# A change to a kernel

A Trainium2 kernel in raw Bass. Each change is traced through the code before it is run; then its result is given, and at the end why.

## The inputs

From the reference program:

~~~python
kernel_name = 'mk_perceiver_d1_seqx_r4_138c11'
~~~

The reference program's inputs, by name, type and shape:

~~~text
x: float32 [32, 64, 256]
ctx_1024: float32 [32, 1601, 256]
L0_xattn_Wq: float32 [256, 256]
L0_xattn_bq: float32 [256]
L0_xattn_Wk: float32 [256, 256]
L0_xattn_bk: float32 [256]
L0_xattn_Wv: float32 [256, 256]
L0_xattn_bv: float32 [256]
L0_xattn_Wp: float32 [256, 256]
L0_xattn_bp: float32 [256]
L0_attn_attn_circuit_params: float32 [16, 16]
L0_attn_ffn_circuit_params: float32 [16]
L0_attn_w1: float32 [1024, 16]
L0_attn_b1: float32 [1024]
L0_attn_w2: float32 [256, 1024]
L0_attn_b2: float32 [256]
L0_attn_gamma1: float32 [256]
L0_attn_beta1: float32 [256]
L0_attn_gamma2: float32 [256]
L0_attn_beta2: float32 [256]
L0_ffn_sg: float32 [704, 256]
L0_ffn_su: float32 [704, 256]
L0_ffn_sd: float32 [256, 704]
L0_ffn_rg: float32 [7, 704, 256]
L0_ffn_ru: float32 [7, 704, 256]
L0_ffn_rd: float32 [7, 256, 704]
L0_ffn_wr: float32 [7, 256]
L0_ffn_rb: float32 [7]
~~~

## The kernel

This version passes the check below. Parts that the changes do not touch are left out, as marked.

~~~python
import numpy as np
from contextlib import ExitStack
import concourse.bass as bass
from concourse import mybir
F32 = mybir.dt.float32
F32R = mybir.dt.float32r
ALU = mybir.AluOpType
ACT = mybir.ActivationFunctionType
AX = mybir.AxisListType
P = 128
B, SQ, D = 32, 64, 256
SK = 1601
H, HD = 16, 16
NC = D // P
PAIRS = H // 2
KG = 401
QK = 4
KT = 13
W = KT * 32
SKP = QK * W
TILES_A_STEP = 2
NT = B * SQ // P
NH = NC * B
KSTEPS = NC * QK
VSTEPS = -(-KT // TILES_A_STEP)
# ... lines 26 to 32 stand in the diff
HALF = PAIRS // NC
RING, TURNED = 5, 6
OWN, DIAG, EXTRA, KEPT, ONES = slice(0, 2), slice(2, 34), slice(34, 35), slice(35, 36), slice(36, 68)
SCALE = float(HD) ** 0.5
EPS = 1e-5
FF = 1024
FC = FF // P
E, EI = 7, 704
EC = -(-EI // P)
NEXP = E + 1
TOK = B * SQ
GT = 4
NG = NT // GT
BR = 256
BJ = BR // P
TOPK = 2
NBLK = (TOPK * TOK + E * (BR - 1)) // BR
HEAD = TOK // BR // 2
NALL = NBLK + 2 * HEAD
SLOTS = NBLK * BJ
PLACES = (1 + TOPK * NT) * P
ASIDE = 528
COMBINED_IN = {NALL - 3: range(0, 4), NALL - 2: range(4, 9), NALL - 1: range(9, NT)}
TWO_PI_PARTS = (6.28125, 2.0 * np.pi - 6.28125)
ROUND = 12582912.0
def quads(h):
    return ((1, 0), (1, 1), (0, 0), (0, 1)) if h % 3 == 1 else ((0, 0), (0, 1), (1, 0), (1, 1))
def turned_slot(h, i):
    return (i, (4, 5, 0, 1)[i], 2 + i)[h % 3]
def steps_in(h):
    n = h // 2
# ... lines 64 to 72 stand in the diff
        self.eng, self.sem, self.n = eng, sem, 0
    def __call__(self, ins):
        self.n += 1
        ins.then_inc(self.sem, 1)
        return self.n
    def wait(self, n=None):
        self.eng.wait_ge(self.sem, self.n if n is None else n)
def attention_and_circuit(nc, ctxT, x, wq, bq, wk, bk, wv, bv, wp, rows, ident, marks, x1_scr, x1_mv, x1_by, x1_rs, x1_ex, w1, b1, w2, wr, rb, rows_scr,
                          wgu, wd, tri, counts):
    with ExitStack() as ctx:
        sb = lambda n, s, d=F32: ctx.enter_context(nc.sbuf_tensor(n, s, d))
        ps = lambda n, s: ctx.enter_context(nc.psum_tensor(n, s, F32))
        sem = lambda n: ctx.enter_context(nc.semaphore(n))
        with ExitStack() as circuit:
            sbc = lambda n, s, d=F32: circuit.enter_context(nc.sbuf_tensor(n, s, d))
            psc = lambda n, s: circuit.enter_context(nc.psum_tensor(n, s, F32))
# ... lines 89 to 108 left out
        keys = sb("a_keys", [P, NC, QK * KG])
        v_even = sb("a_v0", [P, KT, D])
        q_all, q_own = sb("a_q", [P, NC, TOK]), sb("a_qown", [P, 2, NC, 2, SQ])
        probs = sb("a_probs", [P, RING, HALF, W])
        pT = sb("a_pT", [P, TURNED, HALF, W])
        v_odd = sb("a_v1", [P, KT, D])
# ... lines 115 to 126 left out
        wp_sb = sb("a_wp", [P, NC, D])
# ... lines 128 to 131 left out
        nmax, lowest, bias = sb("a_nmax", [P, 2, 2 * HALF]), sb("a_low", [2 * HALF, 2, 32]), sb("a_bias", [P, 4, 2 * HALF])
        esum, extra, sums = sb("a_esum", [P, 2, HALF, 4]), sb("a_ex", [P, HALF]), sb("a_sums", [P, 2, HALF, 4])
        sums_in = sb("a_sin", [P, HALF, 4, 32])
        scale_T, o_part = sb("a_sT", [P, 2 * SQ]), sb("a_op", [P, 2, SQ])
        oT = sb("a_oT", [P, NC, P])
        x_t = sb("a_x", [P, D])
        x_stats = sb("a_xst", [P, 6])
        ps_s, ps_k0, ps_m, ps_o, ps_k1 = ps("a_pss", [P, HALF, 512]), ps("a_psk", [P, 512]), ps("a_psm", [P, 512]), ps("a_pso", [P, 512]), ps("a_psl", [P, 512])
        step_bank = lambda at: ps_k1 if at % 2 else ps_k0
# ... lines 141 to 149 left out
        kv_filled, kv_copied = sem("a_kvf"), sem("a_kvc")
        s_filled, max_ready, max_turned, max_reduced, max_spread, bias_ready = (
            sem("a_sf"), sem("a_mr"), sem("a_mt"), sem("a_mre"), sem("a_ms"), sem("a_br"))
        exp_done, extra_ready, sums_ready, sums_spread, turned = sem("a_ed"), sem("a_er"), sem("a_sur"), sem("a_sus"), sem("a_tu")
        o_filled, sums_filled, sum_inverse, o_scaled_done, o_normed = sem("a_of"), sem("a_suf"), sem("a_sui"), sem("a_od"), sem("a_on")
        y_filled, x1_biased, x1_ready, x1_summed, x1_free = sem("a_yf"), sem("a_xb"), sem("a_x1r"), sem("a_x1s"), sem("a_x1f")
# ... lines 156 to 183 left out
        PE_ORDER = order(
            "weigh.0 project.0 turn_q.0 expand.0 expand.1 expand.2 expand.3 expand.4 expand.5 expand.6 expand.7 contract.0 turn_q.1 expand.8 "
# ... lines 186 to 200 left out
        ANGLES_IN = {(NH - 2, 1): (0, 1), (NH - 2, 2): (2,), (NH - 2, 3): (3,), (NH - 1, 1): (4,), (NH - 1, 2): (5,)}
# ... lines 202 to 205 left out
        row_bank = lambda i: (ps_k0[:], ps_m[:], ps_o[:], ps_k1[:])[i % 4]
        @block.sync
        def _(sp):
# ... lines 209 to 215 left out
            load_x(1, slice(GT, 2 * GT))
            load_x(2, slice(2 * GT, NT))
            sp.dma_start(w_raw[:, 0], wk).then_inc(w_loaded, 16)
            sp.dma_start(w_raw[:, 1], wv).then_inc(w_loaded, 16)
            sp.dma_start(first_ctx[:, 0], ctxT[0]).then_inc(first_loaded, 16)
            for dst, src in ((bk_sb[:], bk), (bv_sb[:], bv), (wp_sb[:], wp), (bp_sb[:], rows[:, 0])):
                sp.dma_start(dst, src).then_inc(const_loaded, 16)
            sp.wait_ge(first_loaded, 16)
            sp.dma_start(first_ctx[:, 1], ctxT[1]).then_inc(first_loaded, 16)
            sp.wait_ge(q_filled, NC * NG)
            def period(h):
                n, k = h // 2, h % 2
                t = h // 4 - 1
                if h % 4 == 0 and t >= 0:
                    sp.wait_ge(x1_free, 16 * t + 1)
                    sp.dma_start(x_t[:], x[t]).then_inc(x_loaded, 16)
# ... lines 232 to 238 stand in the diff
                period(h)
            sp.wait_ge(kv_filled, STEPS * B)
            for dst, src in ((row[:], rows), (id_sb[:], ident), (b1_sb[:], b1), (w2_sb[:], w2), (wr_sb[:], wr), (rb_sb[:], rb)):
                sp.dma_start(dst, src).then_inc(loaded, 16)
# ... lines 243 to 249 stand in the diff
            sp.wait_ge(o_filled, 2 * B)
            for dst, src in ahead:
                sp.dma_start(dst, src).then_inc(stored, 16)
            sp.wait_ge(zeroed, HEADS_ZERO)
            sp.dma_start(rows_scr[0:P, :], heads[:, NT - 1, :]).then_inc(zero_stored, 16)
            for g in range(len(GROUPS)):
                sp.wait_ge(centred[3], g + 1)
                t0, n = GROUPS[g]
                for k in range(TOPK):
                    r0 = (1 + k * NT + t0) * P
                    sp.dma_start(rows_scr[r0:r0 + n * P, :].rearrange("(t p) d -> p t d", p=P), a[:, tiles(g), :]).then_inc(stored, 16)
            sp.wait_ge(stored, 16 * (len(ahead) + TOPK * len(GROUPS)))
        @block.gpsimd
        def _(pool):
            def ctx_high(n, k, src):
                nc.gpsimd.tensor_tensor(out=tick[:], in0=tick[:], in1=tick[:], op=ALU.mult).then_inc(ticked, 1)
                nc.gpsimd.tensor_copy(c_hi[:, n % 2, k], src).then_inc(ctx_hi_done, 1)
            def ctx_low(n, k, src):
                pool.wait_ge(ctx_hi_done, NC * (n - 1) + k + 1)
                for q in range(QK):
                    cols = slice(q * W, (q + 1) * W)
                    last = nc.gpsimd.tensor_tensor(out=c_lo[:, n % 2, k, cols], in0=src[:, cols], in1=c_hi[:, n % 2, k, cols].bitcast(F32), op=ALU.subtract)
                last.then_inc(ctx_split, 1)
# ... lines 273 to 279 stand in the diff
                at = HALF * h + i
                e, r = quads(h)[i]
                pool.wait_ge(exp_done, HALF * (at + 1))
                if at > 0:
                    pool.wait_ge(sums_ready, at)
                nc.gpsimd.tensor_scalar(extra[:], probs[:, at % RING, :, KG - 1], mark[:, EXTRA], None, ALU.mult).then_inc(extra_ready, 1)
                pool.wait_ge(extra_ready, at + 1)
                nc.gpsimd.tensor_tensor(out=sums[:, h % 2, :, 2 * e + r], in0=esum[:, h % 2, :, 2 * e + r], in1=extra[:], op=ALU.subtract).then_inc(sums_ready, 1)
            def spread_sums(h):
                pool.wait_ge(sums_ready, HALF * (h + 1))
                if h > 0:
                    pool.wait_ge(sums_filled, h)
                nc.gpsimd.tensor_tensor(out=sums_in[:].rearrange("p j q b -> p (j q) b"),
                                        in0=sums[:, h % 2].rearrange("p j q -> p (j q)").unsqueeze(2).to_broadcast([P, 4 * HALF, 32]),
                                        in1=mark[:, DIAG].unsqueeze(1).to_broadcast([P, 4 * HALF, 32]), op=ALU.mult).then_inc(sums_spread, 1)
            nc.gpsimd.memset(rows_expo[:], -0.5).then_inc(cleared, 1)
# ... lines 296 to 310 left out
            def period(h):
                n, k = h // 2, h % 2
                less_extra(h, 0)
                if n + 2 < B:
                    if k == 0:
                        pool.wait_ge(kv_filled, STEPS * (n + 1))
# ... lines 317 to 326 left out
            for h in range(NH - 4):
# ... lines 328 to 343 left out
            pool.wait_ge(kv_filled, STEPS * (B - 1))
            for i in range(len(GROUPS) - 1):
                pool.dma_start(x1[:, tiles(i), :], x1_scr[tiles(i)].rearrange("t p d -> p t d")).then_inc(x1_loaded[i], 16)
            period(NH - 4)
            angles_by(0, slice(0, NT - 2))
            period(NH - 3)
            less_extra(NH - 2, 0)
            less_extra(NH - 2, 1)
            pool.wait_ge(kv_filled, STEPS * B)
            nc.gpsimd.memset(expo[:], -0.5).then_inc(expo_set, 1)
            for i in range(0, NT // 2, 4):
                nc.gpsimd.memset(heads[:, i:i + 4, :], 0.0).then_inc(zeroed, 1)
            less_extra(NH - 2, 2)
            for i in range(NT // 2, NT, 4):
                nc.gpsimd.memset(heads[:, i:i + 4, :], 0.0).then_inc(zeroed, 1)
            less_extra(NH - 2, 3)
            spread_sums(NH - 2)
            less_extra(NH - 1, 0)
            pool.wait_ge(by_set, 6)
            pool.wait_ge(x1_loaded[group_of[KNOWN_IN // 2]], 16)
            pool.wait_ge(centred[0], KNOWN_IN // 2)
            for i in range(KNOWN_IN, NT - 2):
# ... lines 366 to 372 stand in the diff
            less_extra(NH - 1, 3)
            spread_sums(NH - 1)
            pool.wait_ge(turned, HALF * NH)
            nc.gpsimd.memset(w1_sb[:].bitcast(F32), 0.0).then_inc(zeroed, 1)
            nc.gpsimd.memset(q_heads[:], 0.0).then_inc(zeroed, 1)
            nc.gpsimd.memset(qc[:, :, 0], 0.0).then_inc(zeroed, 1)
            nc.gpsimd.memset(qT[:].bitcast(F32), 0.0).then_inc(zeroed, 1)
            pool.wait_ge(loaded, 16 * 7)
            pool.wait_ge(zeroed, W1_ZERO)
            nc.gpsimd.tensor_copy(w1_sb[0:3 * HD, :], w1_raw).then_inc(w1_split, 1)
            pool.wait_ge(w1_split, 1)
            nc.gpsimd.tensor_tensor(out=w1_sb[2 * HD:3 * HD, :], in0=w1_raw[2 * HD:, :], in1=w1_sb[2 * HD:3 * HD, :].bitcast(F32), op=ALU.subtract).then_inc(w1_split, 1)
            pool.wait_ge(w1_split, 2)
            pool.wait_ge(expo_set, 2)
            for stage, g in POOL_ORDER:
                if stage == "by":
                    angles_by(1, slice(NT - 2, NT))
                    continue
                n = int(stage[-1])
                pool.wait_ge(var_done[n], g + 1)
# ... lines 393 to 404 stand in the diff
                                         accum_out=esum[:, h % 2, j, 2 * e + r:2 * e + r + 1]).then_inc(exp_done, 1)
            def copy_bias(group):
                act.wait_ge(max_spread, group + 1)
                nc.scalar.copy(bias[:, group % 4, :], ps_m[:, P:P + 2 * HALF]).then_inc(bias_ready, 1)
            def copy_steps(steps):
                for n, s in steps:
                    at = STEPS * n + s
                    act.wait_ge(kv_filled, at + 1)
                    kind, *of = order_of(n)[s]
# ... lines 414 to 420 stand in the diff
                        if n > 1:
                            act.wait_ge(o_filled, NC * (n - 1))
                        if t < KT - 1:
                            nc.scalar.copy(v_of(n)[:, t:t + 2, :], step_bank(at)[:].rearrange("p (t d) -> p t d", t=2)).then_inc(kv_copied, 1)
                        else:
                            nc.scalar.activation(v_of(n)[:, t, :], step_bank(at)[:, 0:D], ACT.Identity, scale=mark[:, KEPT]).then_inc(kv_copied, 1)
            def copy_rows(g):
                for k in range(NC):
                    i = NC * g + k
                    act.wait_ge(q_rows_filled, i + 1)
                    nc.scalar.copy(rowsT[:, k, tokens(g)], row_bank(i)).then_inc(q_rows_copied, 1)
            def queries(g):
                act.wait_ge(wq_loaded, 64)
                for m in range(NC):
                    i = NC * g + m
                    act.wait_ge(q_filled, i + 1)
                    nc.scalar.activation(q_all[:, m, tokens(g)], ps_s[:, i % 4, :], ACT.Identity, bias=bq_sb[:, m:m + 1]).then_inc(q_ready_all, 1)
            def angles(i):
# ... lines 439 to 441 left out
                if 2 * i + 1 >= KNOWN_IN:
                    act.wait_ge(kv_filled, STEPS * B)
# ... lines 444 to 447 left out
                act.wait_ge(first_loaded, 16)
                nc.scalar.copy(c_hi[:, 0, k], first_ctx[:, 0, k, :]).then_inc(ctx0_hi_done, 1)
            act.wait_ge(cleared, 1)
            nc.scalar.activation(esum[:, 0, 0, 0:1], rows_expo[:, 0:1], ACT.Exp).then_inc(cleared, 1)
            copy_rows(0)
            act.wait_ge(w_loaded, 32)
            nc.scalar.copy(w_hi[:], w_raw).then_inc(w_hi_done, 1)
            copy_rows(1)
            queries(0)
            copy_rows(2)
            first_high(0)
            queries(1)
            copy_rows(3)
            first_high(1)
            queries(2)
# ... lines 463 to 491 stand in the diff
            act.wait_ge(kv_filled, STEPS * B)
            def centre(g, n, out, src):
                act.wait_ge(scale_set[n], g + 1)
                if n == 1 and sum(GROUPS[g]) > NT // 2:
                    act.wait_ge(w1_split, 2)
                cols = slice(HD if n == 1 and g < Q_FIRST else 0, D)
                for i in each(g):
                    last = nc.scalar.activation(out[:, i, cols], src[:, i, cols], ACT.Identity, bias=shift[:, i:i + 1], scale=rstd[:, i:i + 1])
                last.then_inc(centred[n], 1)
            for stage, g in ACT_ORDER:
                f = lambda z: flat(z, g)
                if stage == "table":
                    nc.scalar.activation(first_sin[:], x1_ex[:, 0:1], ACT.Sin)
                elif stage == "centre_q":
                    act.wait_ge(scale_set[1], g + 1)
# ... lines 507 to 534 left out
                elif stage == "relu":
                    i, j, g = g, g % FC, g // FC
                    n = GROUPS[g][1]
                    if j == 0 and g == 0:
                        act.wait_ge(o_filled, 2 * B)
                    if j == 0 and g == 1:
                        act.wait_ge(x1_summed, 2 * NT)
                    if j == 0 and g > 1:
                        act.wait_ge(f_filled, units_to(g - 2))
                    act.wait_ge(h_filled, i + 1)
                    nc.scalar.activation(hT[:, g % 2, j, 0:n * P], ps_h[:, i % 2, 0:n * P], ACT.Relu, bias=b1_sb[:, j:j + 1]).then_inc(h_copied, 1)
                elif stage == "centre2":
                    centre(g, 2, a, c)
                elif stage == "centre3":
                    centre(g, 3, a, x1)
                elif stage == "copy_x":
                    act.wait_ge(xt_filled, g + 1)
                    if g > 3:
                        act.wait_ge(l_filled, g - 3)
                    nc.scalar.copy(xT[:, g % 4].rearrange("p k d -> p (k d)"), ps_x[:, g % 2, :]).then_inc(xt_copied, 1)
        @block.vector
        def _(dve):
# ... lines 557 to 563 stand in the diff
                elif at == 2:
# ... lines 565 to 570 stand in the diff
                dve.wait_ge(max_turned, group + 1)
                nc.vector.tensor_reduce(lowest[:, group % 2, :], ps_m[0:2 * HALF, 0:P].rearrange("u (g b) -> u b g", g=QK), AX.X, ALU.min).then_inc(max_reduced, 1)
            def turn(h, i):
                at = HALF * h + i
                dve.wait_ge(exp_done, HALF * (at + 1))
                if i >= 2 and h > 0:
                    dve.wait_ge(o_filled, h)
                nc.vector.transpose(pT[:, turned_slot(h, i)].rearrange("p j k -> p (j k)"), probs[:, at % RING].rearrange("p j k -> p (j k)")).then_inc(turned, 1)
            def normalise(h):
                n, m = h // 2, h % 2
                dve.wait_ge(o_filled, h + 1)
                dve.wait_ge(sums_filled, h + 1)
                if h > 0:
                    dve.wait_ge(o_normed, h)
                nc.vector.reciprocal(scale_T[:], ps_o[:, P:2 * P]).then_inc(sum_inverse, 1)
                dve.wait_ge(sum_inverse, h + 1)
                for e in range(2):
                    cols = slice(SQ * e, SQ * (e + 1))
                    nc.vector.scalar_tensor_tensor(out=o_part[:, e, :], in0=ps_o[:, cols], scalar=mark[:, e:e + 1], in1=scale_T[:, cols],
                                                   op0=ALU.mult, op1=ALU.mult).then_inc(o_scaled_done, 1)
                dve.wait_ge(o_scaled_done, 2 * h + 2)
                b = n % 2
                nc.vector.scalar_tensor_tensor(out=oT[:, m, SQ * b:SQ * (b + 1)], in0=o_part[:, 0, :], scalar=bv_sb[:, m:m + 1],
                                               in1=o_part[:, 1, :], op0=ALU.add, op1=ALU.add).then_inc(o_normed, 1)
            def residual(t):
                dve.wait_ge(x_loaded, 16 * (t + 1))
# ... lines 597 to 603 stand in the diff
                nc.vector.bn_aggr(out=x1_mv[:, t, :], in_=x_stats[:]).then_inc(x1_summed, 1)
            def row_sums(g):
                dve.wait_ge(x_all_loaded[min(g, 2)], 16)
                for t in range(GT * g, GT * (g + 1)):
                    nc.vector.bn_stats(out=rows_stats[:, t, :], in_=x_sb[:, t, :]).then_inc(stat_done, 1)
                for t in range(GT * g, GT * (g + 1)):
                    dve.wait_ge(stat_done, t + 1)
                    nc.vector.bn_aggr(out=rows_mv[:, t, :], in_=rows_stats[:, t, :]).then_inc(aggr_done, 1)
                dve.wait_ge(aggr_done, GT * (g + 1))
                span = slice(GT * g, GT * (g + 1))
                nc.vector.tensor_scalar(rows_vare[:, span], rows_mv[:, span, 1], EPS, None, ALU.add).then_inc(rows_var_done, 1)
            def normalise_rows(g):
                dve.wait_ge(pow_done, g + 1)
                for t in range(GT * g, GT * (g + 1)):
                    nc.vector.tensor_scalar(x_sb[:, t, :], x_sb[:, t, :], rows_mv[:, t, 0:1], rows_rstd[:, t:t + 1],
                                            ALU.subtract, ALU.mult).then_inc(norm_done, 1)
# ... lines 620 to 630 left out
            row_sums(0)
            nc.vector.memset(x_t[:], 0.0).then_inc(x1_free, 1)
            normalise_rows(0)
            row_sums(1)
            normalise_rows(1)
            row_sums(2)
            normalise_rows(2)
            row_sums(3)
            normalise_rows(3)
            dve.wait_ge(w_hi_done, 1)
            nc.vector.tensor_tensor(w_lo[:], w_raw, w_hi[:].bitcast(F32), ALU.subtract).then_inc(w_split, 1)
            first_low(0)
            first_low(1)
            dve.wait_ge(wq_loaded, 64)
            dve.wait_ge(const_loaded, 16 * CONSTS)
            def period(h):
# ... lines 647 to 664 stand in the diff
                period(h)
            ch = Chain(dve, dv)
            affine_done = {}
            def v(ins):
                ch(ins)
                ch.wait()
            def sums(g, n, src):
                for i in each(g):
                    ch(nc.vector.bn_stats(out=stats[:, i, :], in_=src[:, i, :]))
                ch.wait()
                for i in each(g):
                    ch(nc.vector.bn_aggr(out=mv[:, i, :], in_=stats[:, i, :]))
                ch.wait()
                nc.vector.tensor_scalar(vare[:, tiles(g)], mv[:, tiles(g), 1], EPS, None, ALU.add).then_inc(var_done[n], 1)
            def shift_of(g, n):
                dve.wait_ge(rstd_done[n], g + 1)
# ... lines 681 to 684 left out
            for stage, g in DVE_ORDER:
                f = lambda z: flat(z, g)
                if stage == "norms":
                    normalise(NH - 1)
# ... lines 689 to 694 left out
                elif stage == "rows":
                    dve.wait_ge(loaded, 16 * 7)
                    dve.wait_ge(sums_ready, HALF * NH)
# ... lines 698 to 749 left out
        def _(pe):
# ... lines 751 to 754 left out
            def step(n, s):
                at = STEPS * n + s
                if at > 1:
                    pe.wait_ge(kv_copied, at - 1)
                if s == 0 and n > 0:
                    pe.wait_ge(ctx_split, NC * n)
                bank, slot = step_bank(at), n % 2
                kind, *of = order_of(n)[s]
                if kind == "k":
                    m, q = of
                    for k in range(NC):
                        mm = three(bank[:, 0:W], [w[:, 0, k, m * P:(m + 1) * P] for w in (w_hi, w_lo)],
                                   [c[:, slot, k].rearrange("p (t g a) -> p g t a", g=QK, a=32)[:, q] for c in (c_hi, c_lo)], k == 0, k == NC - 1)
                else:
                    for t in range(of[0], min(of[0] + TILES_A_STEP, KT)):
                        for k in range(NC):
                            mm = three(bank[:, (t % 2) * D:(t % 2 + 1) * D], [c[:, slot, k, P * t:P * (t + 1)] for c in (c_hi, c_lo)], [w[:, 1, k, :] for w in (w_hi, w_lo)], k == 0, k == NC - 1)
                mm.then_inc(kv_filled, 1)
            def scores(h, i):
                n, m = h // 2, h % 2
                at = HALF * h + i
                e, r = quads(h)[i]
                if i == 0:
# ... lines 778 to 792 stand in the diff
                    pe.wait_ge(bias_ready, group)
                nc.tensor.transpose(ps_m[0:2 * HALF, 0:P], nmax[:, group % 2, :], a_id_sb[:]).then_inc(max_turned, 1)
            def spread_max(group):
                pe.wait_ge(max_reduced, group + 1)
# ... lines 797 to 809 stand in the diff
                        if h % 3 == 1:
                            moving = pT[:].rearrange("p (e r) j k -> p e r j k", r=2)[:, 0:3:2, :, j, cols]
                        else:
# ... lines 813 to 828 stand in the diff
                for k in range(NC):
                    i = g * NC + k
                    if i >= 4:
                        pe.wait_ge(q_rows_copied, i - 3)
                    for j in range(GT):
                        mm = nc.tensor.transpose(row_bank(i)[:, j * P:(j + 1) * P], x_sb[:, GT * g + j, k * P:(k + 1) * P], a_id_sb[:])
                    mm.then_inc(q_rows_filled, 1)
            def project_in(g):
                pe.wait_ge(q_rows_copied, NC * (g + 1))
                for m in range(NC):
                    i = g * NC + m
                    if i >= 4:
                        pe.wait_ge(q_ready_all, i - 3)
                    for k in range(NC):
                        mm = nc.tensor.matmul(ps_s[:, i % 4, :], wq_sb[:, k, m * P:(m + 1) * P],
                                              rowsT[:, k, tokens(g)], start=(k == 0), stop=(k == NC - 1))
                    mm.then_inc(q_filled, 1)
            pe.wait_ge(wq_loaded, 64)
            turn_rows(0)
            project_in(0)
            turn_rows(1)
            turn_rows(2)
            project_in(1)
            turn_rows(3)
            project_in(2)
            project_in(3)
            pe.wait_ge(w_split, 1)
            pe.wait_ge(ctx0_split, NC)
            pe.wait_ge(cleared, 3)
            for s in range(FIRST_STEPS):
                step(0, s)
# ... lines 860 to 895 stand in the diff
                for _ in range(n):
# ... lines 897 to 903 stand in the diff
                    project_out(NT - 1)
                elif stage == "turn_q":
                    t0, n = GROUPS[g]
                    if g == 0:
                        pe.wait_ge(loaded, 16 * 7)
                    pe.wait_ge(q_ready, g + 1)
                    if g > 0:
                        pe.wait_ge(qt_copied, g)
                    for j in range(n):
                        mm = nc.tensor.transpose(ps_q[:, j * P:(j + 1) * P], qt[:, t0 + j].rearrange("p s d -> p (s d)").bitcast(F32), id_sb[:])
                    mm.then_inc(qt_filled, 1)
                elif stage == "expand":
                    i, j, g = g, g % FC, g // FC
                    t0, n = GROUPS[g]
                    if g == 0:
# ... lines 919 to 925 left out
                elif stage == "contract":
                    at = group_of[g]
                    if g % 2 == 0 or group_of[g - 1] != at:
                        pe.wait_ge(h_copied, FC * (at + 1))
                    if g > 1:
                        pe.wait_ge(f_added, g - 1)
                    for j in range(2):
                        n = 2 * g + j - GROUPS[at][0]
                        for m in range(FC):
                            mm = nc.tensor.matmul(ps_f[:, g % 2, j * D:(j + 1) * D], hT[:, at % 2, m, n * P:(n + 1) * P], w2_sb[:, m, :],
                                                  start=(m == 0), stop=(m == FC - 1))
                    mm.then_inc(f_filled, 1)
                elif stage == "turn_x":
# ... lines 939 to 944 left out
                    for j in range(2):
                        for k in range(NC):
                            mm = nc.tensor.transpose(ps_x[:, g % 2, (NC * j + k) * P:(NC * j + k + 1) * P], a[:, 2 * g + j, k * P:(k + 1) * P], id_sb[:])
                    mm.then_inc(xt_filled, 1)
                elif stage == "logits":
                    pe.wait_ge(xt_copied, g + 1)
                    for j in range(2):
                        i = 2 * g + j
                        for k in range(NC):
                            mm = nc.tensor.matmul(ps_l[:, i * E:(i + 1) * E], xT[:, g % 4, NC * j + k, :], wr_sb[:, k, :], start=(k == 0), stop=(k == NC - 1))
                    mm.then_inc(l_filled, 1)
    return x1, id_sb, gu_raw, d_raw, tri_sb, cnt_sb, lg
def experts(nc, out_stored, rows_scr, ys_scr, wgu, wd, acc, id_sb, gu_raw, d_raw, tri_sb, cnt_sb, lg, out):
    with ExitStack() as ctx:
        sb = lambda n, s, d=F32: ctx.enter_context(nc.sbuf_tensor(n, s, d))
        ps = lambda n, s: ctx.enter_context(nc.psum_tensor(n, s, F32))
        sem = lambda n: ctx.enter_context(nc.semaphore(n))
# ... lines 962 to 1338 left out
        def _(pe):
# ... lines 1340 to 1343 left out
            def turn_rows(b, s):
# ... lines 1345 to 1352 left out
                for k in range(NC):
                    for j in range(BJ):
                        mm = nc.tensor.transpose(ps_x[:, s, k * BR + j * P:k * BR + (j + 1) * P], xb[:, s, j, k * P:(k + 1) * P], id_sb[:])
                mm.then_inc(x_filled, 1)
            def gate_up(b, s, c):
# ... lines 1358 to 1361 left out
                for half in range(2 if c < EC - 1 else 1):
                    cols = slice((2 * c + half) * P, (2 * c + half + 1) * P)
                    for k in range(NC):
                        mm = three(bank[:, half * BR:(half + 1) * BR], [z[:, w, k, cols] for z in (gu_hi, gu_lo)],
                                   [z[:, s, k, :] for z in (x_hi, x_lo)], k == 0, k == NC - 1)
                mm.then_inc(gu_filled, 1)
# ... lines 1368 to 1371 left out
            def down(b, s):
# ... lines 1373 to 1380 left out
                for j in range(BJ):
                    for c in range(EC):
# ... lines 1383 to 1387 left out
                        else:
                            nc.tensor.matmul(out, h_hi[:, s, c, rows], d_lo[:, w, c, :], start=False, stop=False)
                            mm = nc.tensor.matmul(out, h_hi[:, s, c, rows], d_hi[:, w, c, :], start=False, stop=True)
                mm.then_inc(y_filled, 1)
# ... lines 1392 to 1409 left out
            def rank_sums():
                pe.wait_ge(taken_ready, 1)
                for i, within in enumerate((tri_sb, one_sb)):
                    mm = nc.tensor.matmul(ps_y[:, 0, i * D:i * D + NT * E], within[:], taken[:].rearrange("p e t -> p (e t)"), start=True, stop=True)
                mm.then_inc(ranks_filled, 1)
            def fill_table():
                pe.wait_ge(low_hot_ready, 4)
                pe.wait_ge(value_ready, 1)
                for c in range(KT2):
                    mm = nc.tensor.matmul(ps_x[:, 1, 0:2 * SLOTS], low_hot[:, c, :], values[:, c, :], start=(c == 0), stop=(c == KT2 - 1))
                mm.then_inc(table_filled, 1)
# ... lines 1421 to 1435 left out
def kernel(**inputs):
# ... lines 1437 to 1442 left out
    ctx = np.concatenate([ctx[:, :SK - 1].reshape(B, QK, KG - 1, D), np.broadcast_to(ctx[:, None, SK - 1:], (B, QK, 1, D))], axis=2)
    ctx = np.pad(ctx, ((0, 0), (0, 0), (0, W - KG), (0, 0))).reshape(B, QK, KT, 32, D).transpose(0, 2, 1, 3, 4).reshape(B, SKP, D)
    at = np.arange(P)
# ... lines 1446 to 1454 left out
    data = {
# ... lines 1456 to 1471 left out
        "marks": np.concatenate([(at // HD % 2)[:, None] == np.arange(2), (at % 32)[:, None] == np.arange(32), (at >= 32)[:, None],
                                 ((at % 32 < 16) | (at == 16))[:, None], np.ones((P, 32))], axis=1).astype(np.float32),
# ... lines 1474 to 1483 left out
~~~

## The check

Each version is built for the chip and then run in the instruction-level simulator with its race detector on. The run must end, and the outputs must be finite and agree with the reference within bounds. A version can fail by a data race, a semaphore race, a deadlock, NaN or inf, wrong values, a read of memory that it has not written, or a refusal by the build. The simulator fills memory that was never written with NaN and refuses most reads of bytes that still belong to an earlier tile.

## Change 1, to the kernel above

~~~diff
--- before.py
+++ after.py
@@ -26,7 +26,8 @@
 STEPS = KSTEPS + VSTEPS
 K = lambda m, q: ("k", m, q)
 V = lambda t: ("v", t)
-STEP_ORDER = [K(0, 0), K(0, 1), V(0), K(0, 2), V(2), K(0, 3), V(4), K(1, 0), V(6), K(1, 1), V(8), K(1, 2), V(10), K(1, 3), V(12)]
+STEP_ORDER = [K(0, 0), K(0, 1), K(0, 2), K(0, 3), V(0), V(2), K(1, 0), V(4), K(1, 1), K(1, 2), K(1, 3), V(6), V(8), V(10), V(12)]
+FIRST_TILES = 8
 FIRST_ORDER = [K(0, 0), K(0, 1), K(0, 2), K(0, 3), K(1, 0), K(1, 1), V(0), K(1, 2), K(1, 3), V(2), V(4), V(6), V(8), V(10), V(12)]
 FIRST_STEPS = QK
 order_of = lambda n: STEP_ORDER if n else FIRST_ORDER
@@ -64,9 +65,9 @@
     if h < 0:
         plan = [[(0, 4), (0, 5), (0, 6)], [(0, 7), (0, 8), (0, 9)], [(0, 10), (0, 11), (0, 12)], [(0, 13), (0, 14), (1, 0)]]
     elif h % 2 == 0:
-        plan = [[(n + 1, 1), (n + 1, 2)], [(n + 1, 3), (n + 1, 4)], [(n + 1, 5), (n + 1, 6)], [(n + 1, 7), (n + 1, 8)]]
+        plan = [[(n + 1, 1)], [(n + 1, 2), (n + 1, 3)], [(n + 1, 4), (n + 1, 5)], [(n + 1, 6), (n + 1, 7), (n + 1, 8)]]
     else:
-        plan = [[(n + 1, 9), (n + 1, 10)], [(n + 1, 11), (n + 1, 12)], [(n + 1, 13), (n + 1, 14)], [(n + 2, 0)]]
+        plan = [[(n + 1, 9)], [(n + 1, 10), (n + 1, 11)], [(n + 1, 12), (n + 1, 13)], [(n + 1, 14), (n + 2, 0)]]
     return [[z for z in quarter if z[0] < B] for quarter in plan]
 class Chain:
     def __init__(self, eng, sem):
@@ -232,7 +233,7 @@
                 if n + 2 < B:
                     sp.wait_ge(ctx_split, NC * (n + 1) + k)
                     load_ctx(n + 2, k)
-                if h % 4 == 0 and t >= 0:
+                if h % 4 == 1 and t >= 0:
                     sp.wait_ge(x1_summed, 2 * t + 2)
                     sp.dma_start(x1_scr[t], x_t[:]).then_inc(x1_free, 16)
             for h in range(NH - 2):
@@ -243,7 +244,7 @@
             sp.wait_ge(x1_free, 16 * (NT - 1) + 1)
             sp.dma_start(x_t[:], x[NT - 1]).then_inc(x_loaded, 16)
             sp.dma_start(x1[:, NT - 2, :], x1_scr[NT - 2]).then_inc(x1_loaded[group_of[-1]], 16)
-            sp.wait_ge(s_filled, HALF * NH)
+            sp.wait_ge(s_filled, HALF * HALF * NH)
             sp.dma_start(w1_raw, w1).then_inc(loaded, 16)
             sp.wait_ge(x1_summed, 2 * NT)
             sp.dma_start(x1[:, NT - 1, :], x_t[:]).then_inc(x1_loaded[group_of[-1]], 16)
@@ -273,7 +274,7 @@
             def own_queries(n):
                 pool.wait_ge(q_ready_all, NC * (n // 8 + 1))
                 if n > 1:
-                    pool.wait_ge(s_filled, HALF * 2 * (n - 1))
+                    pool.wait_ge(s_filled, HALF * HALF * NC * (n - 1))
                 for e in range(2):
                     nc.gpsimd.tensor_scalar(q_own[:, n % 2, :, e, :], q_all[:, :, n * SQ:(n + 1) * SQ], mark[:, e:e + 1], None, ALU.mult).then_inc(q_owned, 1)
             def less_extra(h, i):
@@ -366,7 +367,7 @@
                 last = nc.gpsimd.tensor_scalar(u[:, i, :], x1[:, i, :], x1_by[:, 0, i:i + 1], x1_by[:, 1, i:i + 1], ALU.mult, ALU.add)
             last.then_inc(centred[0], 1)
             less_extra(NH - 1, 1)
-            pool.wait_ge(s_filled, HALF * NH)
+            pool.wait_ge(s_filled, HALF * HALF * NH)
             pool.wait_ge(o_filled, NC * (B - 1))
             nc.gpsimd.memset(c[:].rearrange("p t (h d) -> p (t h) d", d=HD)[:, :, 0], 0.0).then_inc(zeroed, 1)
             less_extra(NH - 1, 2)
@@ -393,12 +394,12 @@
                 nc.gpsimd.tensor_tensor(out=rstd[:, tiles(g)], in0=vare[:, tiles(g)], in1=expo[:, tiles(g)], op=ALU.pow).then_inc(rstd_done[n], 1)
         @block.scalar
         def _(act):
-            def exponentials(h, i):
+            def exponentials(h, i, some=range(HALF)):
                 at = HALF * h + i
                 e, r = quads(h)[i]
                 group = 2 * h + i // 2
                 act.wait_ge(bias_ready, group + 1)
-                for j in range(HALF):
+                for j in some:
                     z = probs[:, at % RING, j, 0:KG]
                     at_bias = HALF * (i % 2) + j
                     nc.scalar.activation(z, z, ACT.Exp, bias=bias[:, group % 4, at_bias:at_bias + 1], scale=-1.0,
@@ -414,7 +415,7 @@
                     if kind == "k":
                         m, q = of
                         if n > 0:
-                            act.wait_ge(s_filled, HALF * (2 * (n - 1) + m + 1))
+                            act.wait_ge(s_filled, HALF * HALF * (NC * (n - 1) + m + 1))
                         nc.scalar.activation(keys[:, m, q * KG:(q + 1) * KG], step_bank(at)[:, 0:KG], ACT.Identity, bias=bk_sb[:, m:m + 1]).then_inc(kv_copied, 1)
                     else:
                         t = of[0]
@@ -463,29 +464,40 @@
             queries(3)
             act.wait_ge(const_loaded, 16 * CONSTS)
             copy_steps([(0, s) for s in range(FIRST_STEPS)])
+            FORMER, LATTER = range(HALF // 2), range(HALF // 2, HALF)
             def period(h):
                 steps = steps_in(h)
                 if h >= 0:
-                    exponentials(h, 1)
+                    exponentials(h, 1, FORMER)
                     copy_bias(2 * h + 1)
+                    exponentials(h, 1, LATTER)
                 copy_steps(steps[0])
                 for i in ANGLES_IN.get((h, 1), ()):
                     angles(i)
                 if h >= 0:
-                    exponentials(h, 2)
+                    exponentials(h, 2, FORMER)
+                copy_steps(steps[1][:1])
                 for i in ANGLES_IN.get((h, 2), ()):
                     angles(i)
-                copy_steps(steps[1])
+                if h >= 0:
+                    exponentials(h, 2, LATTER)
+                copy_steps(steps[1][1:])
                 if h + 1 < NH:
                     copy_bias(2 * h + 2)
                 if h >= 0:
-                    exponentials(h, 3)
+                    exponentials(h, 3, FORMER)
+                copy_steps(steps[2][:1])
+                if h >= 0:
+                    exponentials(h, 3, LATTER)
                 for i in ANGLES_IN.get((h, 3), ()):
                     angles(i)
-                copy_steps(steps[2])
+                copy_steps(steps[2][1:])
                 if h + 1 < NH:
-                    exponentials(h + 1, 0)
-                copy_steps(steps[3])
+                    exponentials(h + 1, 0, FORMER)
+                copy_steps(steps[3][:1])
+                if h + 1 < NH:
+                    exponentials(h + 1, 0, LATTER)
+                copy_steps(steps[3][1:])
             for h in range(-1, NH):
                 period(h)
             act.wait_ge(expo_set, 1)
@@ -557,7 +569,6 @@
             def take_scores(h, i):
                 at = HALF * h + i
                 group = 2 * h + i // 2
-                dve.wait_ge(s_filled, at + 1)
                 if at >= RING:
                     dve.wait_ge(sums_ready, at - RING + 1)
                     dve.wait_ge(turned, at - RING + 1)
@@ -565,6 +576,7 @@
                     dve.wait_ge(ctx_split, NC)
                 for j in range(HALF):
                     at_max = HALF * (i % 2) + j
+                    dve.wait_ge(s_filled, HALF * at + j + 1)
                     nc.vector.tensor_scalar(probs[:, at % RING, j, 0:KG], ps_s[:, j, 0:KG], -SCALE, None,
                                             ALU.mult, ALU.min, accum_out=nmax[:, group % 2, at_max:at_max + 1]).then_inc(max_ready, 1)
             def reduce_max(group):
@@ -597,7 +609,7 @@
                 nc.vector.tensor_tensor(x_t[:], x_t[:], bp_sb[:], ALU.add).then_inc(x1_biased, 1)
                 dve.wait_ge(x1_biased, t + 1)
                 dve.wait_ge(y_filled, t + 1)
-                nc.vector.tensor_tensor(x_t[:], ps_m[:, D:2 * D], x_t[:], ALU.add).then_inc(x1_ready, 1)
+                nc.vector.tensor_tensor(x_t[:], ps_o[:, D:2 * D], x_t[:], ALU.add).then_inc(x1_ready, 1)
                 dve.wait_ge(x1_ready, t + 1)
                 nc.vector.bn_stats(out=x_stats[:], in_=x_t[:]).then_inc(x1_summed, 1)
                 dve.wait_ge(x1_summed, 2 * t + 1)
@@ -647,18 +659,18 @@
                 for i in range(HALF):
                     if h + 1 < NH:
                         take_scores(h + 1, i)
-                    if i == 1 and h % 4 == 0 and h > 0:
+                    if i == 2 and h > 0:
+                        normalise(h - 1)
+                    if i == 2 and h % 4 == 1 and h > 4:
                         residual(h // 4 - 1)
                     if h >= 0:
                         turn(h, i)
-                    if i == 0 and h > 0:
-                        normalise(h - 1)
                     if i % 2 == 1 and h + 1 < NH:
                         reduce_max(2 * (h + 1) + i // 2)
                     if h == NH - 1:
                         for z in TURNS_IN[i]:
                             if z == 0:
-                                dve.wait_ge(s_filled, HALF * NH)
+                                dve.wait_ge(s_filled, HALF * HALF * NH)
                             round_turns(z)
                             leave_turns(z)
             for h in range(-1, NH):
@@ -778,15 +790,15 @@
                     pe.wait_ge(q_owned, 2 * n + 2)
                     last_step = max(z for z, of in enumerate(order_of(n)) if of[0] == "k" and of[1] == m)
                     pe.wait_ge(kv_copied, STEPS * n + last_step + 1)
-                if at > 0:
-                    pe.wait_ge(max_ready, HALF * at)
-                else:
+                if at == 0:
                     pe.wait_ge(q_ready_all, NC * NG)
-                for g in range(QK):
-                    for j in range(HALF):
+                for j in range(HALF):
+                    if at > 0:
+                        pe.wait_ge(max_ready, HALF * (at - 1) + j + 1)
+                    for g in range(QK):
                         mm = nc.tensor.matmul(ps_s[32 * g:32 * g + 32, j, 0:KG], q_own[32 * j:32 * j + 32, n % 2, m, e, 32 * r:32 * r + 32],
                                               keys[32 * j:32 * j + 32, m, g * KG:(g + 1) * KG], start=True, stop=True)
-                mm.then_inc(s_filled, 1)
+                    mm.then_inc(s_filled, 1)
             def turn_max(group):
                 pe.wait_ge(max_ready, 2 * HALF * (group + 1))
                 if group > 0:
@@ -797,13 +809,16 @@
                 for g in range(QK):
                     mm = nc.tensor.matmul(ps_m[32 * g:32 * g + 32, P:P + 2 * HALF], lowest[:, group % 2, :], a_id_sb[0:2 * HALF, 0:2 * HALF], start=True, stop=True)
                 mm.then_inc(max_spread, 1)
-            def weigh(h):
+            def weigh(h, some):
                 n, m = h // 2, h % 2
-                pe.wait_ge(turned, HALF * (h + 1))
-                pe.wait_ge(kv_copied, STEPS * (n + 1))
-                if h > 0:
-                    pe.wait_ge(o_normed, h)
-                for t in range(KT):
+                if some.start == 0:
+                    pe.wait_ge(turned, HALF * (h + 1))
+                    pe.wait_ge(kv_copied, STEPS * (n + 1))
+                    if h > 0:
+                        pe.wait_ge(o_normed, h)
+                    if h % 4 == 1 and h > 4:
+                        pe.wait_ge(x1_ready, (h - 1) // 4)
+                for t in some:
                     for j in range(HALF):
                         p = HALF * m + j
                         cols = slice(32 * t, 32 * t + 32)
@@ -813,16 +828,17 @@
                             first = h % 3
                             moving = pT[:, first:first + 4, j, cols]
                         mm = nc.tensor.matmul(ps_o[32 * j:32 * j + 32, 0:P], v_of(n)[:, t, 32 * p:32 * p + 32], moving, start=(t == 0), stop=(t == KT - 1))
-                mm.then_inc(o_filled, 1)
+                if some.stop == KT:
+                    mm.then_inc(o_filled, 1)
+            def spread(h):
                 pe.wait_ge(sums_spread, h + 1)
                 for j in range(HALF):
                     mm = nc.tensor.matmul(ps_o[32 * j:32 * j + 32, P:2 * P], mark[:, ONES], sums_in[:, j].rearrange("p q b -> p (q b)"), start=True, stop=True)
                 mm.then_inc(sums_filled, 1)
             def project_out(t):
                 pe.wait_ge(o_normed, 4 * t + 4)
-                pe.wait_ge(bias_ready, min(8 * t + 10, 2 * NH))
                 for e in range(NC):
-                    mm = nc.tensor.matmul(ps_m[:, D:2 * D], oT[:, e, :], wp_sb[:, e, :], start=(e == 0), stop=(e == NC - 1))
+                    mm = nc.tensor.matmul(ps_o[:, D:2 * D], oT[:, e, :], wp_sb[:, e, :], start=(e == 0), stop=(e == NC - 1))
                 mm.then_inc(y_filled, 1)
             def turn_rows(g):
                 pe.wait_ge(norm_done, GT * (g + 1))
@@ -860,36 +876,40 @@
             scores(0, 0)
             def period(h):
                 steps = steps_in(h)
-                if h > 0:
-                    weigh(h - 1)
                 if h + 1 < NH:
                     scores(h + 1, 1)
+                if h >= 0:
+                    spread_max(2 * h + 1)
                 for z in steps[0]:
                     step(*z)
-                    if h % 4 == 0 and h > 0 and z == steps[0][0]:
-                        project_out(h // 4 - 1)
-                if h % 4 == 0 and h > 0 and not steps[0]:
-                    project_out(h // 4 - 1)
-                if h % 4 == 0 and h > 0:
-                    pe.wait_ge(x1_ready, h // 4)
+                if h > 0:
+                    weigh(h - 1, range(FIRST_TILES))
+                if h + 1 < NH:
+                    scores(h + 1, 2)
+                for z in steps[1][:1]:
+                    step(*z)
                 if h + 1 < NH:
                     turn_max(2 * h + 2)
-                    scores(h + 1, 2)
-                for z in steps[1]:
+                for z in steps[1][1:]:
                     step(*z)
+                if h > 0:
+                    weigh(h - 1, range(FIRST_TILES, KT))
+                    spread(h - 1)
+                if h % 4 == 1 and h > 4:
+                    project_out(h // 4 - 1)
                 if h + 1 < NH:
+                    scores(h + 1, 3)
                     spread_max(2 * h + 2)
-                    scores(h + 1, 3)
                 for z in steps[2]:
+                    step(*z)
+                if h + 2 < NH:
+                    scores(h + 2, 0)
+                for z in steps[3][:1]:
                     step(*z)
                 if h + 1 < NH:
                     turn_max(2 * h + 3)
-                if h + 2 < NH:
-                    scores(h + 2, 0)
-                for z in steps[3]:
+                for z in steps[3][1:]:
                     step(*z)
-                if h + 1 < NH:
-                    spread_max(2 * h + 3)
             for h in range(-1, NH):
                 period(h)
             def idle_work(n):
@@ -897,7 +917,8 @@
                     nc.tensor.matmul(ps_f[:, 1, 0:D], id_sb[:], w2_sb[:, 0, :], start=True, stop=True)
             for stage, g in PE_ORDER:
                 if stage == "weigh":
-                    weigh(NH - 1)
+                    weigh(NH - 1, range(KT))
+                    spread(NH - 1)
                     pe.wait_ge(loaded, 16 * 7)
                     idle_work(6)
                 elif stage == "project":
~~~

### Trace

1. Hunks in order.
   - `STEP_ORDER` is permuted and `FIRST_TILES = 8` is added. `steps_in` redistributes the steps over quarters.
   - Sync: the store of `x_t` moves to `h % 4 == 1`, and a `s_filled` wait is multiplied by HALF.
   - Pool: two `s_filled` waits are rescaled.
   - ACT: `exponentials` takes `some`, and the K-copy wait is rescaled. Periods interleave halves of exponentials with copies.
   - DVE: `take_scores` waits per head column j. `residual` reads `ps_o[:, D:2 * D]`. `normalise(h - 1)` moves to i == 2 and `residual` to h % 4 == 1.
   - PE: `scores` loops j outside and increments per j. `weigh` is split and `spread` separated. `project_out` writes `ps_o[:, D:2 * D]` and loses its `bias_ready` wait. The period is reordered.

2. Step order. K(0,q) are at indices 0..3, V at 4, 5, 7, 11..14, and K(1,q) at 6, 8, 9, 10. An even period issues 1 | 2,3 | 4,5 | 6,7,8 of batch n+1. An odd one issues 9 | 10,11 | 12,13 | 14 and (n+2,0). All 15 occur once per batch, and h = -1 is unchanged.

3. Is `s_filled` counted alike everywhere? Each `scores(h, i)` now gives 4 increments, one per j, so quarter `at` ends at 4*(at+1).
   - DVE waits for `HALF * at + j + 1`: for at=0 this is 1..4, and for at=255 it is 1021..1024.
   - Full waits are `HALF * HALF * NH` = 1024. `own_queries` for n=2 waits 16*2*1 = 32, the end of h=1. The K copy for n=1, m=0 waits 16, the end of h=0. All agree.

4. May `scores` overwrite a `ps_s` bank still being read? For at=5, j=2 the wait is `max_ready` >= 4*4+3 = 19. That is the reader of quarter 4, j=2, and DVE reads j in order. The other j lie in other banks, since `ps_s` is [P, HALF, 512] fp32, one 2 KiB bank per j. Closed by `pe.wait_ge(max_ready, HALF * (at - 1) + j + 1)`.

5. Can the new K and V placement deadlock? In period h=2n, `copy_steps` for (n+1,4), V(0), waits `o_filled` >= 2n, which `weigh(2n-1)` gives. PE issues that earlier in the same period, before `steps[2]`. (n+1,6), K(1,0), waits `s_filled` >= 16*(2n+2), the end of `scores(2n+1, 3)`, issued before `steps[2]`. `scores(2n+2, 0)` needs K(0,3), index 3, and finds it issued in quarter 1. `scores(2n+3, 0)` in the odd period needs index 10, issued in quarter 1 there. No cycle.

6. The max chain. `turn_max(2h+3)` runs at the end of period h, and `spread_max(2h+3)` opens period h+1 as `spread_max(2 * h + 1)`. DVE's `reduce_max(2(h+1)+1)` falls at i=3 of period h, and ACT's `copy_bias(2h+1)` comes after the former half of exponentials(h,1), which uses group 2h. `turn_max(2h+2)` needs that copy, and it is reached without waiting for later PE work. The order holds.

7. DVE's i == 2 order: `take_scores(h+1, 2)`, `normalise(h-1)`, `residual`, `turn(h, 2)`. PE issues `scores(h+1, 2)`, `turn_max`, the rest of `weigh(h-1)`, `spread(h-1)`. `turn_max(2h+2)` needs maxima from i=0,1, already taken. `normalise` then gets both its semaphores. `spread` needs `sums_spread`; the Pool lines placing most `spread_sums` calls are left out.

8. Does splitting `weigh` disturb the open accumulation in `ps_o`? Between tiles 7 and 8 PE runs `scores` (`ps_s`), `step` (`ps_k0`/`ps_k1`) and `turn_max` (`ps_m`). None writes `ps_o`, so no start flag clears its bits. `spread` and `project_out` start only after tile 12. The accumulation survives.

9. `project_out` now: which accesses surround it? At h=5, t = 5//4-1 = 0. PE issues the end of `weigh(4)`, then `spread(4)`, then `project_out(0)`. Its only wait is `pe.wait_ge(o_normed, 4 * t + 4)` = 4, the completion of `normalise(3)`, done in DVE period 4. It reads `oT[:, e, :]`, all 128 columns for both e, and writes `ps_o[:, 256:512]`.

10. What does DVE do then? In period 5, i=2, it runs `normalise(4)`: waits `o_filled` >= 5 and `sums_filled` >= 5, both incremented before `project_out(0)`. With h=4: n=2, m=0, b=0, so it writes `oT[:, 0, 0:64]`. Those bytes hold head group 0 of batch 0, which `project_out(0)` still has to read. Does anything make `normalise(4)` wait for the projection? Its waits are `o_filled`, `sums_filled`, `o_normed` >= 4, `sum_inverse` and `o_scaled_done`; none is `y_filled`. `y_filled` is waited for only in `residual(0)`, after `normalise(4)` on DVE. In the reverse direction `o_normed` >= 4 does not cover 5. The read and the overwrite are unordered.

11. Was this closed before? There the projection ran in period 4, before `weigh(4)` was issued in period 5. TensorE matmuls complete in program order, so `o_filled` = 5 implied the projection had finished. Moving it to `h % 4 == 1`, after `weigh(h-1)`, removes that order. `oT` is `[P, NC, P]`, with no second copy.

12. Second overlap at the same place: `normalise(4)` reads `ps_o[:, P:2 * P]` and `ps_o[:, cols]` on VectorE while `project_out(0)` writes columns 256:512 of that same bank in all four quadrants. The Trainium skill's PSUM page says different engines on one bank and quadrant collide even at disjoint columns. Nothing orders these either.

13. Remaining places. `residual(0)` reads after `y_filled` >= 1, and the next writer `weigh(5)` waits `x1_ready` >= 1; this side is ordered. Store of `x_t` at h=5 waits `x1_summed` >= 2; the load at h=8 waits `x1_free` >= 17. For the last in-loop tile, h=61 gives t=14, and sync's range to 61 includes it; the `oT` conflict recurs with `normalise(60)`.

14. Weighing: counters and cycle checks hold over the printed lines. The first fault met is in period 5, on `oT` (PE read against DVE write) and on the bank `ps_o` (PE write against DVE read). It exists on every schedule as missing order, so the race detector should report it before any wrong value is compared. The forecast is a data race.

Verdict before the run: it fails with a data race (chance of passing: 4 in 100).

### Result

The version failed with a data race.

~~~text
PsumBankConflict: PSUM bank conflict (core 0): DVE READ(a_pso) and the earlier PE WRITE(a_pso) both use PSUM bank 6, partitions 0-31, and nothing orders them: the earlier instruction is PE instruction #1297 and engine DVE is only synchronized with PE instructions through #1295.
Prior Instruction I-12316 :  PE Matmult out=[dt.float32@a_pso_set+256:[[512, 128], [1, 256]]] in=[dt.float32@a_wp_set+256:[[512, 128], [1, 256]], dt.float32@a_oT_set+128:[[256, 128], [1, 128]]] start_tensor_calc=False stop_tensor_calc=True tile_size=(128, 128) tile_position=(0, 0)  update:S[a_yf]++1
Current Instruction I-6540 : DVE Reciprocal wait:S[a_on]>=4 out=[dt.float32@a_sT_set:[[128, 128], [1, 128]]] in=[dt.float32@a_pso_set+128:[[512, 128], [1, 128]]]  update:S[a_sui]++1
~~~

## Trying a fix

Steps 9 to 12 already found it. The earlier access is the last matmul of `project_out`, writing `a_pso` from column 256 in bank 6; the current one is `normalise`'s reciprocal at column 128, waiting `a_on` >= 4. DVE is synchronized through PE #1295, while that matmul is #1297.

~~~diff
--- before.py
+++ after.py
@@ -895,7 +895,8 @@
                 if h > 0:
                     weigh(h - 1, range(FIRST_TILES, KT))
-                    spread(h - 1)
                 if h % 4 == 1 and h > 4:
                     project_out(h // 4 - 1)
+                if h > 0:
+                    spread(h - 1)
                 if h + 1 < NH:
                     scores(h + 1, 3)
~~~

`spread(h - 1)` now follows the projection, so `sums_filled` >= h covers both of its matmuls before `normalise(h - 1)` reads `ps_o` or overwrites `oT`. `residual` comes after that `normalise`, hence also after `spread`. The projection's `o_normed` wait was already met by `weigh(h - 1)`, so no cycle appears, and no accumulation is open. Counts and space stay unchanged. The remaining risk is a hidden fault in the tail, whose `ps_o` users are partly left out. Chance of passing: 80 in 100.

The patched version passed the check.

The run confirms that the reordered `period` passes the whole check; it was not run on a chip. The patch cures the fault: `sums_filled` now counts a matmul issued after both projection matmuls, so both overlaps are ordered. It keeps every part of the change and adds no wait, but places `spread` behind the projection. A `y_filled` wait in `normalise(h - 1)` for `h % 4 == 1` and `h > 4` is another place; it was not run.

## Why change 1 failed

Rule, from the message and the Trainium skill's PSUM page: two engines on one bank and quadrant must be ordered, whatever the columns. Before the change the projection wrote `ps_m` and was issued before `weigh(4)`, whose `o_filled` increment therefore covered it. On a chip, accesses that met would raise `PSUM_COLLISION`, and the reader would mostly get wrong data (not run).

The trace in hindsight. The forecast was right. Steps 9 to 12 decided it, and step 12 names the very pair of the message. Step 7 rested on left-out Pool lines for most `spread_sums` calls. The pass of the patched version, whose only difference is the order of `project_out` and `spread`, leaves no check failure from the rescaled `s_filled` counts, the split `weigh` or the reordered steps. The `oT` overlap of step 10 is named by no message, and the patched order removes it as well.

To carry over. When a matmul is moved past the one whose semaphore another engine awaits, or its output is put in a PSUM bank that another engine reads or writes, check that a wait on one side or the other still orders them, both for the bank at disjoint columns and for any overwrite of the operands that the matmul reads.
